# A change to a kernel

A Trainium2 kernel in raw Bass. Each change is traced through the code before it is run; then its result is given, and at the end why.

## The inputs

From the reference program:

~~~python
kernel_name = 'mk_hybrid_d1_jaxref_r8_67dea5'
~~~

The reference program's inputs, by name, type and shape:

~~~text
L0_attn_a_x: float32 [8, 512, 128]
L0_attn_a_Wi: float32 [128, 512]
L0_attn_a_bi: float32 [512]
L0_attn_a_Wx: float32 [256, 384]
L0_attn_a_bx: float32 [384]
L0_attn_a_Wdt: float32 [64, 256]
L0_attn_a_bdt: float32 [256]
L0_attn_a_A_log: float32 [256, 64]
L0_attn_a_Dp: float32 [256]
L0_attn_a_Wo: float32 [256, 128]
L0_attn_a_bo: float32 [128]
L0_attn_a_gamma: float32 [128]
L0_attn_a_beta: float32 [128]
L0_attn_b_Lambda_re: float32 [64]
L0_attn_b_Lambda_im: float32 [64]
L0_attn_b_B: float32 [64, 128, 2]
L0_attn_b_C: float32 [128, 64, 2]
L0_attn_b_D: float32 [128]
L0_attn_b_log_step: float32 [64, 1]
L0_ffn_Wg: float32 [128, 8]
L0_ffn_W1: float32 [8, 128, 256]
L0_ffn_W2: float32 [8, 128, 256]
L0_ffn_W3: float32 [8, 256, 128]
~~~

## The kernel

This version passes the check below. Parts that the changes do not touch are left out, as marked.

~~~python
from contextlib import ExitStack
import concourse.bass as bass
from concourse import mybir
ALU = mybir.AluOpType
ACT = mybir.ActivationFunctionType
F32 = mybir.dt.float32
BF16 = mybir.dt.bfloat16
I32 = mybir.dt.int32
AX_X = mybir.AxisListType.X
NB, L, D = 8, 512, 128
DI, NS = 256, 64
E, HID = 8, 256
TT = L // 128
PAIRS = DI // 2
HALF = PAIRS // 2
QUADS, PER_QUAD = 4, 16
EPS = 1e-5
LOWEST = -1e30
DUOS, DUO_HALF = PAIRS // 2, PAIRS // 4
# ... lines 20 to 30 stand in the diff
    return tile_at(m, 2 * e + 1) + 1 + Y_LAG
S5_AT = MOE_AT[1] + output_at(1, E - 1) + ADD_LAG + 1
# ... lines 33 to 45 stand in the diff
    (0, "H", "xnT"), (2, "G", "in0"), (3, "H", "in1"), (5, "G", "in2"), (6, "H", "in3"), (10, "G", "draw"),
    (11, "H", "Bp"), (12, "G", "C0"), (13, "H", "C1"), (16, "G", "dt0"), (17, "H", "dt1"))]
for _m, _s in MOE_AT.items():
    PE_STEPS += [(_s + tile_at(_m, _j), "post", "H", f"h{_m}_{_j}") for _j in range(2 * E)]
    PE_STEPS += [(_s + tile_at(_m, _j) + 1, "post", "G", f"g{_m}_{_j}") for _j in range(2 * E)]
    PE_STEPS += [(_s + output_at(_m, _e), "post", "Y", f"y{_m}_{_e}") for _e in range(E)]
PE_STEPS.sort(key=lambda s: (s[0], s[1] != "post"))
SLOT = {name: slot for slot, _, _, name in PE_STEPS}
BANK = {name: bank for _, _, bank, name in PE_STEPS}
# ... lines 55 to 59 left out
    return sorted([(MOE_AT[m], "lg", 0)] + [(MOE_AT[m] + tile_at(m, j), "h", j) for j in range(2 * E)]
                  + [(MOE_AT[m] + tile_at(m, j) + 1, "g", j) for j in range(2 * E)]
                  + [(MOE_AT[m] + output_at(m, e), "y", e) for e in range(E)], key=lambda s: s[0])
# ... lines 63 to 66 left out
class Turn:
    def __init__(self, b, pre, post, pres, posts):
        self.b, self.pre, self.post, self.pres, self.posts = b, pre, post, pres, posts
    def before(self, name):
        bank = BANK[name]
        steps = [s for s in PE_STEPS if s[2] == bank]
        per = {kind: sum(s[1] == kind for s in steps) for kind in ("pre", "post")}
        here = [s[3] for s in steps if (s[1] == "pre" and self.pre) or (s[1] == "post" and self.post)]
        return 1 + self.pres * per["pre"] + self.posts * per["post"] + here.index(name)
def both(one, other):
    left = [[next(g), g] for g in (one, other)]
    while left:
        first = min(left, key=lambda n: n[0])
# ... lines 80 to 85 stand in the diff
    todo = [[t, next(t, None)] for t in tasks]
    for slot in range(PAIRS if pair else 0):
        pair(slot)
        for t in todo:
            while t[1] is not None and t[1] <= slot:
                t[1] = next(t[0], None)
    while any(t[1] is not None for t in todo):
        t = min((t for t in todo if t[1] is not None), key=lambda t: t[1])
        t[1] = next(t[0], None)
def hybrid_kernel(nc, x, Wi, bi, Wx, bx, Wdt, bdt, A_log, Dp, Wo, bo, gamma, beta, Lre, Lim, SB, SC, SD, log_step,
                  Wg, W1, W2, W3, c_ident, c_sel, c_wsum, c_rev, u_rows, out):
    d_rows = nc.dram_tensor("d_rows", (NB, DI, L), F32, kind="Internal").ap()
    b_rows = nc.dram_tensor("b_rows", (NB, NS, L), F32, kind="Internal").ap()
    with ExitStack() as ctx:
        def sb(name, shape, dt=F32):
            return ctx.enter_context(nc.sbuf_tensor(name, shape, dt))
        def sem(name):
            return ctx.enter_context(nc.semaphore(name))
# ... lines 104 to 109 left out
        hbi = sb("hbi", [128, 4]); bxd = sb("bxd", [NS, 1]); bxb = sb("bxb", [NS, 1]); bxc = sb("bxc", [128, 2])
        bdts = sb("bdts", [128, 2]); dps_ = sb("dps_", [128, 2]); bcs = sb("bcs", [128, 3, D])
# ... lines 112 to 115 left out
        cosT = sb("cosT", [128, L]); sinT = sb("sinT", [128, L]); rT = sb("rT", [128, L]); sdt = sb("sdt", [128, 1])
        xnew = sb("xnew", [128, TT, D]); xn = sb("xn", [128, TT, D]); xnT = sb("xnT", [128, L])
        th = sb("th", [128, 2, L]); vh = sb("vh", [128, 2, L]); spa, du, dl = th, th, vh
        xs = sb("xs", [128, 2, L]); sres = sb("sres", [128, 2, L])
        draw = sb("draw", [NS, L]); btmp = sb("btmp", [NS, L]); cm = sb("cm", [128, 2, L])
        dr = sb("dr", [128, 2, QUADS, L]); ur = sb("ur", [128, 2, QUADS, L]); br = sb("br", [128, PER_QUAD, L])
        cg = sb("cg", [128, 2, L]); xd = sb("xd", [128, 2, L]); resa = sb("resa", [128, TT, D])
# ... lines 123 to 130 stand in the diff
        bb, cc = nrm[0:NS, :, :], x1[:, 0:2, :].rearrange("p j (c n) -> p j c n", c=2)
        zt = [tq[:, 0, :], tq[:, 1, :], sq[:, 0, :], sq[:, 1, :]]
        yT = zt[2]
        banks = {n: ctx.enter_context(nc.psum_tensor("bank" + n, [128, 512], F32)) for n in "HGY"}
        da = [ctx.enter_context(nc.psum_tensor(f"da{j}", [128, 2, 512], F32)) for j in range(D_RING)]
        ys = ctx.enter_context(nc.psum_tensor("ys", [128, 512], F32))
        filled = {n: sem("filled" + n) for n in "HGY"}
# ... lines 138 to 159 stand in the diff
            weave(None, [pre_a(Turn(-1, True, False, 0, 0))])
            scan(Turn(0, True, False, 1, 0))
# ... lines 162 to 165 left out
        def tasks_of(t, pre_a, post, extra=()):
            return ([post(t)] if t.post else []) + ([pre_a(t)] if t.pre else []) + list(extra)
        @block.sync
        def _(sp):
# ... lines 170 to 202 left out
            assert len(loaded) == EARLY_LOADS + LATE_LOADS
            def store_b(t):
                i = t.b + 1
# ... lines 206 to 214 stand in the diff
                sp.wait_ge(steps_stored[half], 32 * i + 32)
                sp.nop(nofuse=True)
                if not known(i, 1):
                    sp.wait_ge(decay_ready, PAIRS * (i - 1) + HALF * (half + 1))
                    sp.nop(nofuse=True)
                    sp.wait_ge(product_ready, DUOS * (i - 1) + DUO_HALF * (half + 1))
                    sp.nop(nofuse=True)
                for rows_, dst, landed in ((d_rows, dr, delta_in), (u_rows, ur, input_in)):
                    src = rows_[i, 128 * half:128 * half + 128, :].rearrange("(i q) t -> i (q t)", q=QUADS)
                    sp.dma_start(dst[:, half, :, :].rearrange("p q t -> p (q t)"), src.unsqueeze(1).to_broadcast([32, QUADS, QUADS * L])).then_inc(landed[half], 16)
            def load_b(i, chunk):
# ... lines 226 to 230 left out
                src = b_rows[i].rearrange("(j n) t -> j (n t)", j=QUADS)[:, PER_CHUNK * chunk * L:PER_CHUNK * (chunk + 1) * L]
                sp.dma_start(br[:, PER_CHUNK * chunk:PER_CHUNK * (chunk + 1), :].rearrange("p n t -> p (n t)"),
                             src.unsqueeze(0).to_broadcast([32, QUADS, PER_CHUNK * L])).then_inc(b_in[chunk], 16)
            def pre_a(t):
                i = t.b + 1
                first = known(t.b, 0)
                if not first:
                    yield PRE_AT - 14
                    sp.wait_ge(normed[0], 4 * i)
                    sp.nop(nofuse=True)
                    sp.dma_start(xnew[:, :, :], x[i].rearrange("(a p) c -> p a c", p=128)).then_inc(x_in, 16)
                yield SLOT["Bp"] + 4
                store_b(t)
                yield HALF + 18
# ... lines 245 to 255 stand in the diff
                    for chunk in (1, 2):
                        yield HALF + 18 + 16 * chunk
                        load_b(i, chunk)
            def post(t):
                c = t.b - 1
                yield 0
                if not known(c, 1):
                    sp.wait_ge(x_out, 16 * c)
                    sp.nop(nofuse=True)
                sp.dma_start(x1[:, :, :], x[c].rearrange("(a p) c -> p a c", p=128)).then_inc(residual_in, 16)
# ... lines 266 to 283 left out
        def _(pe):
# ... lines 285 to 298 left out
            nc.tensor.matmul(banks["H"][:, 0:3 * D], ones1, rows[:, :, :].rearrange("a n c -> a (n c)"),
                             start=True, stop=True).then_inc(rows_spread, 1)
            pe.wait_ge(setup_done, 1)
            def diagonal_setup():
                yield MATRICES_AT
                pe.wait_ge(late_loads, 16 * LATE_LOADS)
                pe.wait_ge(matrices_ready, 1)
                for j in range(4):
                    nc.tensor.transpose(banks["Y"][:, j * 64:(j + 1) * 64], bb[:, j, :], ident[0:64, 0:64])
                for j in range(2):
                    ins = nc.tensor.transpose(banks["Y"][:, 256 + j * 128:256 + (j + 1) * 128], cc[:, j, :, :].rearrange("h c p -> h (c p)"), ident[:, :])
                ins.then_inc(matrices_turned, 1)
            def pre_a(t):
# ... lines 312 to 315 left out
                for m in range(4):
                    yield SLOT[f"in{m}"]
                    p = claim(t, f"in{m}")
                    if m == 0:
                        pe.wait_ge(drained[BANK["xnT"]], t.before("xnT") + 1)
                    is_filled(t, f"in{m}", nc.tensor.matmul(p[:, :], wi[:, m * 128:(m + 1) * 128], xnT[:, :],
                                                            start=True, stop=True))
                for name, lhs in (("draw", lambda k: wx[:, k, 0:NS]), ("Bp", lambda k: wx[:, k, NS:2 * NS]),
                                  ("C0", lambda k: wx[:, k, 2 * NS:2 * NS + 128]),
                                  ("C1", lambda k: wx[:, k, 2 * NS + 128:2 * NS + 256])):
# ... lines 326 to 332 stand in the diff
                    is_filled(t, name, ins)
                for m in range(2):
                    yield SLOT[f"dt{m}"]
                    p = claim(t, f"dt{m}")
                    if m == 0:
                        pe.wait_ge(drained[BANK["draw"]], t.before("draw") + 1)
                    is_filled(t, f"dt{m}", nc.tensor.matmul(p[:, :], wdt[:, m * 128:(m + 1) * 128], draw[:, :],
                                                            start=True, stop=True))
            def moe(t, m):
# ... lines 342 to 346 left out
                for slot, name, n in moe_pe(m):
                    yield slot
                    if name == "lg":
                        p = claim(t, f"lg{m}")
                        for a in range(TT):
                            ins = nc.tensor.matmul(p[:, a * E:(a + 1) * E], nT[:, a * 128:(a + 1) * 128], wg[:, :],
# ... lines 353 to 357 left out
                                                                        nT[:, :], start=True, stop=True))
# ... lines 359 to 364 stand in the diff
                                                       w3[:, n, k, :], start=(k == 0), stop=(k == 1))
                        is_filled(t, f"y{m}_{n}", ins)
            def post(t):
# ... lines 368 to 374 stand in the diff
                                               start=(k == 0), stop=(k == 1))
                is_filled(t, "z", ins)
                yield from moe(t, 1)
                yield SLOT["uT"]
                pe.wait_ge(normed[3], 4 * c + 4)
                turn_tiles(t, "uT", lambda a: nrm[:, a, :])
                yield SLOT["P1"]
                for k, name in enumerate(("P1", "P2")):
                    p = claim(t, name)
                    if k == 0:
                        pe.wait_ge(drained[BANK["uT"]], t.before("uT") + 1)
                    is_filled(t, name, nc.tensor.matmul(p[:, :], mb[:, k, :], nT[:, :], start=True, stop=True))
                yield SLOT["s5"]
# ... lines 388 to 394 stand in the diff
                turn_tiles(t, "s5t", lambda a: yT[:, a * 128:(a + 1) * 128])
                yield from moe(t, 2)
            def scan(t):
                def sum_states(group):
                    n, half = group % PER_QUAD, group // PER_QUAD
                    pe.wait_ge(scanned, DUOS * t.b + 2 * group + 2)
                    if n == 0 and not known(32 * t.b + group, 1):
                        pe.wait_ge(ys_taken, 2 * t.b + half)
                    for q in range(QUADS):
                        ins = nc.tensor.matmul(ys[32 * q:32 * q + 32, :], wsum[:, :], h[:, (2 * group + q // 2) % H_RING, q % 2, :],
                                               start=(n == 0), stop=(n == PER_QUAD - 1))
                    ins.then_inc(summed, 1)
                def pair(k):
# ... lines 408 to 416 left out
        def _(act):
            A = nc.scalar.activation
            def got(t, name):
                act.wait_ge(filled[BANK[name]], t.before(name) + 1)
                return banks[BANK[name]]
            def copy_out(t, name, dst, src=None, func=ACT.Copy, **kw):
                p = got(t, name)
                A(dst, p[:, :] if src is None else src(p), func, **kw).then_inc(drained[BANK[name]], 1)
            act.wait_ge(loads, 16 * EARLY_LOADS)
            A(al[:, :, :], al[:, :, :], ACT.Exp).then_inc(setup_a, 1)
            act.wait_ge(setup_done, 1)
            def diagonal_setup():
                yield 1
                act.wait_ge(late_loads, 16 * LATE_LOADS)
                A(s5w[:, 0:1], s5p[:, 2:3], ACT.Exp).then_inc(diagonal_a, 1)
                yield 8
                act.wait_ge(angles_ready, 1)
# ... lines 434 to 453 stand in the diff
                if not known(i, 1):
                    act.wait_ge(b_stored, 16 * i)
                    act.wait_ge(gate_ready, 2 * i)
                copy_out(t, "Bp", btmp[:, :], lambda p: p[0:NS, :], ACT.Identity, bias=bxb[:, 0:1])
                for m in range(2):
                    yield SLOT[f"C{m}"] + 1
                    copy_out(t, f"C{m}", cm[:, m, :], None, ACT.Identity, bias=bxc[:, m:m + 1])
# ... lines 461 to 469 stand in the diff
                yield SLOT["dt1"] + 4
                act.wait_ge(exp_ready, i + 1)
                A(spa[:, :, :], spa[:, :, :], ACT.Ln, bias=one_col[:, 0:1]).then_inc(log_ready, 1)
            def moe(t, m):
# ... lines 474 to 476 left out
                for j in range(2 * E):
                    yield SLOT[f"h{m}_{j}"] + 1
                    p = got(t, f"h{m}_{j}")
# ... lines 480 to 493 stand in the diff
                    duo = k // 2
                    if k % HALF == 0:
                        act.wait_ge(delta_in[half], 16 * t.b + 16)
                    if k % 2 == 0 and not known(DUOS * t.b + duo, D_RING):
# ... lines 498 to 537 stand in the diff
                        return
                    half, n, q = tile_of(k)
                    duo = k // 2
# ... lines 541 to 543 left out
                        pool.wait_ge(b_in[n // PER_CHUNK], 16 * t.b + 16)
# ... lines 545 to 551 stand in the diff
        @block.vector
        def _(v):
            V = nc.vector
            step = [0]
            def got(t, name):
                v.wait_ge(filled[BANK[name]], t.before(name) + 1)
                return banks[BANK[name]]
            def drain(name, ins):
                ins.then_inc(drained[BANK[name]], 1)
# ... lines 561 to 576 left out
            chain(V.tensor_copy(bcs[:, :, :].rearrange("p n c -> p (n c)"), banks["H"][:, 0:3 * D]))
# ... lines 578 to 580 left out
            def diagonal_setup():
# ... lines 582 to 654 left out
                chain(V.tensor_scalar(rT[:, :], cosT[:, :], 0.0, er, ALU.mult, ALU.add))
                yield MATRICES_AT + 2
                v.wait_ge(matrices_turned, 1)
# ... lines 658 to 664 stand in the diff
                v.wait_ge(stats_ready[k], 4 * i + 4)
                v.nop(nofuse=True)
                for a in range(TT):
# ... lines 668 to 703 stand in the diff
            def take_sums(b, half, t, at):
                yield at
# ... lines 706 to 766 stand in the diff
                for slot, name, n in moe_v(m):
                    yield slot
                    if name == "h":
                        p = got(t, f"h{m}_{n}")
                        v.wait_ge(hidden_tanh_ready, 4 * E * c + 2 * E * (m - 1) + n + 1)
                        drain(f"h{m}_{n}", V.scalar_tensor_tensor(sq[:, n % 2, :], tq[:, n % 2, :], 1.0, p[:, :],
                                                                  ALU.add, ALU.mult))
                    elif name == "g":
                        p = got(t, f"g{m}_{n}")
                        v.wait_ge(drained[BANK[f"h{m}_{n}"]], t.before(f"h{m}_{n}") + 1)
                        if n >= 4:
                            v.wait_ge(filled["Y"], t.before(f"y{m}_{n // 2 - 2}") + 1)
# ... lines 779 to 789 stand in the diff
                        drain(f"y{m}_{n}", ins)
                v.wait_ge(added, n0 + (TT - 1) * E)
                v.wait_ge(drained["Y"], t.before(f"y{m}_{E - 1}") + 1)
            def post(t):
# ... lines 794 to 796 left out
                p = got(t, "z")
                v.wait_ge(res_ready, c + 1)
# ... lines 799 to 833 stand in the diff
                yield SLOT["s5t"] + 1
# ... lines 835 to 841 stand in the diff
                def pair(k):
                    if k % 2 == 0:
                        return
                    duo = k // 2
                    v.wait_ge(decay_ready, PAIRS * t.b + k + 1)
                    v.wait_ge(product_ready, DUOS * t.b + duo + 1)
                    if not known(DUOS * t.b + duo, H_RING):
                        v.wait_ge(summed, DUO_HALF * t.b + (duo - H_RING) // 2 + 1)
                    V.tensor_tensor_scan(h[:, duo % H_RING, :, :].rearrange("p a t -> p (a t)"),
# ... lines 851 to 857 stand in the diff
        'L0_attn_a_A_log', 'L0_attn_a_Dp', 'L0_attn_a_Wo', 'L0_attn_a_bo', 'L0_attn_a_gamma', 'L0_attn_a_beta',
# ... lines 859 to 883 left out
~~~

## The check

Each version is built for the chip and then run in the instruction-level simulator with its race detector on. The run must end, and the outputs must be finite and agree with the reference within bounds. A version can fail by a data race, a semaphore race, a deadlock, NaN or inf, wrong values, a read of memory that it has not written, or a refusal by the build. The simulator fills memory that was never written with NaN and refuses most reads of bytes that still belong to an earlier tile.

## Change 1, to the kernel above

~~~diff
--- before.py
+++ after.py
@@ -20,11 +20,11 @@
 D_RING, W_RING, H_RING = 2, 3, 4
 CHUNKS, PER_CHUNK = 4, 4
 SUM_AT = 6
-Y_LAG = 5
+Y_LAG = 4
 ADD_LAG = 1
 PI = 3.141592653589793
-MOE_AT = {1: 22, 2: 91}
-QUARTER_SLOTS = {1: 8, 2: 8}
+MOE_AT = {1: 26, 2: 92}
+QUARTER_SLOTS = {1: 7, 2: 7}
 def tile_at(m, j):
     return QUARTER_SLOTS[m] * j // 4
 def output_at(m, e):
@@ -33,13 +33,14 @@
 GATES_AT, RES_AT = 24, 36
 MATRICES_AT = 46
 PRE_AT = 61
-LN_AT = [PRE_AT - 8, 7, 13, S5_AT, MOE_AT[2] - 9]
-RSTD_LAG, NORM_LAG = 3, 5
-ROUTE = 17
+LN_AT = [PRE_AT - 8, 7, 17, S5_AT, MOE_AT[2] - 10]
+RSTD_LAG, NORM_LAG = 4, 6
+ROUTE = 14
 EARLY_LOADS, LATE_LOADS = 20, 15
+GAP_TILE = 2
 PE_STEPS = [
     (5, "post", "Y", "z"), (MOE_AT[1] - 1, "post", "Y", "x1T"), (MOE_AT[1], "post", "Y", "lg1"),
-    (S5_AT + 7, "post", "Y", "uT"), (S5_AT + 10, "post", "H", "P1"), (S5_AT + 10, "post", "G", "P2"),
+    (S5_AT + 8, "post", "Y", "uT"), (S5_AT + 10, "post", "H", "P1"), (S5_AT + 10, "post", "G", "P2"),
     (S5_AT + 17, "post", "H", "s5"), (S5_AT + 20, "post", "Y", "s5t"),
     (MOE_AT[2] - 2, "post", "Y", "x3T"), (MOE_AT[2], "post", "Y", "lg2"),
 ] + [(PRE_AT + _n, "pre", _b, _name) for _n, _b, _name in (
@@ -80,6 +81,8 @@
         yield first[0]
         first[0] = next(first[1], None)
         left = [n for n in left if n[0] is not None]
+def gap_of(p):
+    return p[:, 300:300 + TT]
 def known(n, below):
     return isinstance(n, int) and n < below
 def weave(pair, tasks):
@@ -123,8 +126,8 @@
         w = sb("w", [128, W_RING, 2, L]); h = sb("h", [128, H_RING, 2, L])
         y3 = sb("y3", [128, 2, L])
         z = sb("z", [128, TT, D]); x1 = sb("x1", [128, TT, D]); nrm = sb("nrm", [128, TT, D]); nT = sb("nT", [128, L])
-        bst = sb("bst", [128, 5, TT, 6]); bag = sb("bag", [128, 5, TT, 2]); var = sb("var", [128, 5, TT]); rs = sb("rs", [128, 5, TT])
-        lg = sb("lg", [128, TT, E]); rt = sb("rt", [128, 8, TT, E]); rc = sb("rc", [128, 8, TT])
+        bst = sb("bst", [128, 5, TT, 6]); bag = sb("bag", [128, 5, TT, 2]); var = sb("var", [128, 5, TT]); rs = sb("rs", [128, 5, TT]); nm = sb("nm", [128, 5, TT])
+        lg = sb("lg", [128, TT, E]); rt = sb("rt", [128, 6, TT, E]); rc = sb("rc", [128, 3, TT])
         tq = sb("tq", [128, 2, L]); sq = sb("sq", [128, 2, L]); aq = sb("aq", [128, 4, L])
         rows, ones1 = aq[0:1, 0, 0:3 * D].rearrange("a (n c) -> a n c", n=3), aq[0:1, 1, 0:128]
         sbt, sct = z[0:NS, 0:2, :].rearrange("p a c -> p (a c)").rearrange("p (h j) -> p h j", j=2), z[:, 2, :].rearrange("p (n j) -> p n j", j=2)
@@ -138,22 +141,22 @@
         drained = {n: sem("drained" + n) for n in "HGY"}
         loads = sem("loads"); late_loads = sem("late_loads"); x_in = sem("x_in"); residual_in = sem("residual_in"); x_out = sem("x_out")
         ones_ready = sem("ones_ready"); angles_ready = sem("angles_ready"); matrices_ready = sem("matrices_ready")
-        setup_done = sem("setup_done"); setup_chain = sem("setup_chain"); rows_spread = sem("rows_spread")
+        setup_done = sem("setup_done"); outputs_scaled = sem("outputs_scaled"); setup_chain = sem("setup_chain"); rows_spread = sem("rows_spread")
         matrices_turned = sem("matrices_turned"); setup_a = sem("setup_a"); diagonal_a = sem("diagonal_a")
         steps_stored = [sem("steps_stored0"), sem("steps_stored1")]; b_stored = sem("b_stored")
         delta_in = [sem("delta_in0"), sem("delta_in1")]; input_in = [sem("input_in0"), sem("input_in1")]
         b_in = [sem(f"b_in{c}") for c in range(CHUNKS)]
         decay_ready = sem("decay_ready"); product_ready = sem("product_ready")
         scanned = sem("scanned"); summed = sem("summed"); ys_taken = sem("ys_taken")
-        gate_ready = sem("gate_ready"); direct_ready = sem("direct_ready"); c_ready = sem("c_ready"); res_ready = sem("res_ready")
+        gate_ready = sem("gate_ready"); skip_ready = sem("skip_ready"); direct_ready = sem("direct_ready"); c_ready = sem("c_ready"); res_ready = sem("res_ready")
         stats_ready = [sem(f"stats_ready{k}") for k in range(5)]; moments_ready = [sem(f"moments_ready{k}") for k in range(5)]; variance_ready = [sem(f"variance_ready{k}") for k in range(5)]
         rstd_ready = [sem(f"rstd_ready{k}") for k in range(5)]; normed = [sem(f"normed{k}") for k in range(5)]
-        tanh_ready = sem("tanh_ready"); silu_ready = sem("silu_ready"); abs_ready = sem("abs_ready"); exp_ready = sem("exp_ready"); log_ready = sem("log_ready")
-        steps_ready = sem("steps_ready")
-        gated_ready = sem("gated_ready"); scaled_ready = sem("scaled_ready"); x1_ready = sem("x1_ready"); shifted_ready = sem("shifted_ready")
-        gap_ready = sem("gap_ready"); gap_exp_ready = sem("gap_exp_ready"); routed = sem("routed")
+        tanh_ready = sem("tanh_ready"); biased_ready = sem("biased_ready"); abs_ready = sem("abs_ready"); relu_ready = sem("relu_ready"); exp_ready = sem("exp_ready"); log_ready = sem("log_ready")
+        inputs_ready = sem("inputs_ready")
+        sums_gated = sem("sums_gated"); scaled_ready = sem("scaled_ready"); x1_ready = sem("x1_ready"); shifted_ready = sem("shifted_ready")
+        gap_ready = sem("gap_ready"); gap_tanh_ready = sem("gap_tanh_ready"); routed = sem("routed")
         hidden_tanh_ready = sem("hidden_tanh_ready"); added = sem("added")
-        turned_ready = sem("turned_ready"); diagonal_scanned = sem("diagonal_scanned"); real_ready = sem("real_ready"); imaginary_ready = sem("imaginary_ready")
+        sin_ready = sem("sin_ready"); turned_ready = sem("turned_ready"); diagonal_scanned = sem("diagonal_scanned"); real_ready = sem("real_ready")
         sequence_done = sem("sequence_done")
         block = ctx.enter_context(nc.Block())
         def turns(eng, pre_a, scan, post):
@@ -206,9 +209,13 @@
                 sp.wait_ge(drained[BANK["Bp"]], t.before("Bp") + 1)
                 sp.nop(nofuse=True)
                 sp.dma_start(b_rows[i], btmp[:, :]).then_inc(b_stored, 16)
-            def store_steps(i, half):
+            def store_steps(t, half):
+                i = t.b + 1
                 for n, rows_ in enumerate((d_rows, u_rows)):
-                    sp.wait_ge(steps_ready, 4 * i + 2 * half + n + 1)
+                    if n == 0:
+                        sp.wait_ge(drained[BANK[f"dt{half}"]], t.before(f"dt{half}") + 1)
+                    else:
+                        sp.wait_ge(inputs_ready, 2 * i + half + 1)
                     sp.nop(nofuse=True)
                     sp.dma_start(rows_[i, 128 * half:128 * half + 128, :].rearrange("(i q) t -> q i t", q=QUADS), (dl, du)[n][:, half, :]).then_inc(steps_stored[half], 16)
             def load_steps(i, half):
@@ -245,11 +252,11 @@
                 for chunk in range(CHUNKS if first else 1):
                     load_b(i, chunk)
                 yield SLOT["dt1"] + 10
-                store_steps(i, 0)
+                store_steps(t, 0)
                 yield SLOT["dt1"] + 12
                 load_steps(i, 0)
                 yield SLOT["dt1"] + 14
-                store_steps(i, 1)
+                store_steps(t, 1)
                 if first:
                     load_steps(i, 1)
                 else:
@@ -326,7 +333,8 @@
                     yield SLOT[name]
                     p = claim(t, name)
                     if name == "draw":
-                        pe.wait_ge(silu_ready, 4 * i + 2)
+                        for m in range(2):
+                            pe.wait_ge(drained[BANK[f"in{m}"]], t.before(f"in{m}") + 1)
                     o = p[0:NS, :] if name in ("draw", "Bp") else p[:, :]
                     for k in range(2):
                         ins = nc.tensor.matmul(o, lhs(k), xs[:, k, :], start=(k == 0), stop=(k == 1))
@@ -359,6 +367,8 @@
                     else:
                         p = claim(t, f"y{m}_{n}")
                         pe.wait_ge(drained[BANK[f"g{m}_{2 * n + 1}"]], t.before(f"g{m}_{2 * n + 1}") + 1)
+                        if n == 0:
+                            pe.wait_ge(outputs_scaled, 1)
                         for a in range(TT):
                             for k in range(2):
                                 ins = nc.tensor.matmul(p[:, a * 128:(a + 1) * 128], aq[:, (2 * n + k) % 4, a * 128:(a + 1) * 128],
@@ -368,7 +378,7 @@
                 c = t.b - 1
                 yield SLOT["z"]
                 p = claim(t, "z")
-                pe.wait_ge(gated_ready, 2 * c + 2)
+                pe.wait_ge(ys_taken, 2 * c + 2)
                 for a in range(TT):
                     for k in range(2):
                         ins = nc.tensor.matmul(p[:, a * 128:(a + 1) * 128], y3[:, k, a * 128:(a + 1) * 128], wo[:, k, :],
@@ -388,7 +398,7 @@
                 p = claim(t, "s5")
                 pe.wait_ge(real_ready, c + 1)
                 nc.tensor.matmul(p[:, :], mc[:, 0, :], zt[0], start=True, stop=False)
-                pe.wait_ge(imaginary_ready, c + 1)
+                pe.wait_ge(drained[BANK["P2"]], t.before("P2") + 1)
                 is_filled(t, "s5", nc.tensor.matmul(p[:, :], mc[:, 1, :], zt[1], start=False, stop=True))
                 yield SLOT["s5t"]
                 pe.wait_ge(drained[BANK["s5"]], t.before("s5") + 1)
@@ -434,20 +444,25 @@
                 A(s5w[:, 3:4], s5w[:, 2:3], ACT.Exp).then_inc(diagonal_a, 1)
                 A(s5w[:, 6:7], s5w[:, 4:5], ACT.Sin).then_inc(diagonal_a, 1)
                 A(s5w[:, 7:8], s5w[:, 5:6], ACT.Sin).then_inc(diagonal_a, 1)
+            def normalize(k, i, at, src, dst):
+                yield at + NORM_LAG
+                act.wait_ge(rstd_ready[k], 3 * i + 3)
+                for a in range(TT):
+                    A(dst[:, a, :], src[:, a, :], ACT.Identity, bias=nm[:, k, a:a + 1], scale=rs[:, k, a:a + 1]).then_inc(normed[k], 1)
             def pre_a(t):
                 i = t.b + 1
+                yield from normalize(0, i, LN_AT[0], xnew, xn)
                 yield SLOT["xnT"] + 1
                 copy_out(t, "xnT", xnT[:, :])
                 for m in range(4):
                     yield SLOT[f"in{m}"] + 1
                     p = got(t, f"in{m}")
                     if m >= 2:
-                        act.wait_ge(silu_ready, 4 * i + m - 1)
+                        act.wait_ge(drained[BANK[f"in{m - 2}"]], t.before(f"in{m - 2}") + 1)
                     elif not known(i, 1):
                         act.wait_ge(steps_stored[m], 32 * i)
                     A(th[:, m % 2, :], p[:, :], ACT.Tanh, bias=hbi[:, m:m + 1], scale=0.5).then_inc(tanh_ready, 1)
-                    A(vh[:, m % 2, :], p[:, :], ACT.Identity, bias=hbi[:, m:m + 1], scale=0.5)\
-                        .then_inc(drained[BANK[f"in{m}"]], 1)
+                    A(p[:, :], p[:, :], ACT.Identity, bias=hbi[:, m:m + 1], scale=0.5).then_inc(biased_ready, 1)
                 yield SLOT["draw"] + 1
                 copy_out(t, "draw", draw[:, :], lambda p: p[0:NS, :], ACT.Identity, bias=bxd[:, 0:1])
                 yield SLOT["Bp"] + 1
@@ -461,9 +476,9 @@
                 for m in range(2):
                     yield SLOT[f"dt{m}"] + 1
                     p = got(t, f"dt{m}")
-                    if m == 0:
-                        act.wait_ge(silu_ready, 4 * i + 4)
+                    act.wait_ge(drained[BANK[f"in{m + 2}"]], t.before(f"in{m + 2}") + 1)
                     A(spa[:, m, :], p[:, :], ACT.Abs, bias=bdts[:, m:m + 1]).then_inc(abs_ready, 1)
+                    A(p[:, :], p[:, :], ACT.Relu, bias=bdts[:, m:m + 1]).then_inc(relu_ready, 1)
                 yield SLOT["dt1"] + 2
                 act.wait_ge(abs_ready, 2 * i + 2)
                 A(spa[:, :, :], spa[:, :, :], ACT.Exp, scale=-1.0).then_inc(exp_ready, 1)
@@ -480,14 +495,26 @@
                     if j >= 2:
                         act.wait_ge(drained[BANK[f"h{m}_{j - 2}"]], t.before(f"h{m}_{j - 2}") + 1)
                     A(tq[:, j % 2, :], p[:, :], ACT.Tanh, scale=0.5).then_inc(hidden_tanh_ready, 1)
-                    if j == 2:
+                    if j == GAP_TILE:
                         act.wait_ge(gap_ready, 2 * c + m)
-                        A(rc[:, 5, :], rc[:, 4, :], ACT.Exp).then_inc(gap_exp_ready, 1)
+                        A(rc[:, 2, :], gap_of(banks[BANK[f"lg{m}"]]), ACT.Tanh, scale=0.5).then_inc(gap_tanh_ready, 1)
             def post(t):
+                c = t.b - 1
+                yield from normalize(1, c, LN_AT[1], z, nrm)
+                yield from normalize(2, c, LN_AT[2], x1, nrm)
                 yield from moe(t, 1)
+                yield from normalize(3, c, LN_AT[3], x1, nrm)
                 yield SLOT["uT"] + 1
                 copy_out(t, "uT", nT[:, :])
+                yield from normalize(4, c, LN_AT[4], x1, nrm)
                 yield from moe(t, 2)
+            def skips(t):
+                b = t.b
+                for half in range(2):
+                    yield GATES_AT + 3 * half
+                    if half == 0 and not known(b, 1):
+                        act.wait_ge(ys_taken, 2 * b)
+                    A(xd[:, half, :], xs[:, half, :], ACT.Copy, scale=dps_[:, half:half + 1]).then_inc(skip_ready, 1)
             def scan(t):
                 def pair(k):
                     half, n, q = tile_of(k)
@@ -498,40 +525,65 @@
                         act.wait_ge(scanned, DUOS * t.b + duo - D_RING + 1)
                     A(da[duo % D_RING][:, k % 2, 1:L], dr[:, half, q, 1:L], ACT.Exp,
                       scale=nega[:, QUADS * half + q, n:n + 1]).then_inc(decay_ready, 1)
-                weave(pair, tasks_of(t, pre_a, post, [diagonal_setup()] if known(t.b, 1) else []))
+                weave(pair, [skips(t)] + tasks_of(t, pre_a, post, [diagonal_setup()] if known(t.b, 1) else []))
             turns(act, pre_a, scan, post)
         @block.gpsimd
         def _(pool):
+            G = nc.gpsimd
             def rstd(k, i, at):
                 yield at
                 pool.wait_ge(variance_ready[k], i + 1)
-                nc.gpsimd.tensor_tensor(rs[:, k, :], var[:, k, :], mhalf[:, :], ALU.pow).then_inc(rstd_ready[k], 1)
+                G.tensor_tensor(rs[:, k, :], var[:, k, :], mhalf[:, :], ALU.pow).then_inc(rstd_ready[k], 1)
+                pool.wait_ge(rstd_ready[k], 3 * i + 1)
+                G.tensor_tensor(nm[:, k, :], bag[:, k, :, 0], rs[:, k, :], ALU.mult).then_inc(rstd_ready[k], 1)
+                pool.wait_ge(rstd_ready[k], 3 * i + 2)
+                G.tensor_scalar(nm[:, k, :], nm[:, k, :], -1.0, None, ALU.mult).then_inc(rstd_ready[k], 1)
             pool.wait_ge(loads, 16 * EARLY_LOADS)
+            pool.wait_ge(late_loads, 16 * LATE_LOADS)
+            flat3 = w3[:, :, :, :].rearrange('p e k c -> p (e k c)')
+            G.tensor_scalar(flat3, flat3, 0.25, None, ALU.mult).then_inc(outputs_scaled, 1)
             pool.wait_ge(setup_done, 1)
             def pre_a(t):
-                yield from rstd(0, t.b + 1, LN_AT[0] + RSTD_LAG)
+                i = t.b + 1
+                yield from rstd(0, i, LN_AT[0] + RSTD_LAG)
+                for half in range(2):
+                    yield SLOT["dt1"] + 11 + 2 * half
+                    if half == 0:
+                        for m in range(4):
+                            pool.wait_ge(drained[BANK[f"in{m}"]], t.before(f"in{m}") + 1)
+                    pool.wait_ge(drained[BANK[f"dt{half}"]], t.before(f"dt{half}") + 1)
+                    G.tensor_tensor(du[:, half, :], dl[:, half, :], xs[:, half, :], ALU.mult).then_inc(inputs_ready, 1)
             def post(t):
                 c = t.b - 1
                 yield from rstd(1, c, LN_AT[1] + RSTD_LAG)
                 pool.wait_ge(residual_in, 16 * c + 16)
-                nc.gpsimd.tensor_tensor(x1[:, :, :], x1[:, :, :], bcs[:, 2:3, :].to_broadcast([128, TT, D]), ALU.add).then_inc(shifted_ready, 1)
-                for k in range(2, 5):
-                    yield from rstd(k, c, LN_AT[k] + RSTD_LAG)
+                G.tensor_tensor(x1[:, :, :], x1[:, :, :], bcs[:, 2:3, :].to_broadcast([128, TT, D]), ALU.add).then_inc(shifted_ready, 1)
+                yield LN_AT[1] + NORM_LAG + 3
+                pool.wait_ge(normed[1], 4 * c + 4)
+                G.tensor_tensor(nrm[:, :, :], nrm[:, :, :], bcs[:, 1:2, :].to_broadcast([128, TT, D]), ALU.mult).then_inc(scaled_ready, 1)
+                pool.wait_ge(scaled_ready, c + 1)
+                pool.wait_ge(shifted_ready, c + 1)
+                G.tensor_tensor(x1[:, :, :], nrm[:, :, :], x1[:, :, :], ALU.add).then_inc(x1_ready, 1)
+                yield from rstd(2, c, LN_AT[2] + RSTD_LAG)
+                yield from rstd(3, c, LN_AT[3] + RSTD_LAG)
+                yield from rstd(4, c, LN_AT[4] + RSTD_LAG)
             def gates(t):
                 b = t.b
                 for half in range(2):
-                    yield GATES_AT + 2 + 3 * half
+                    yield GATES_AT + 3 + 3 * half
                     if half == 0:
                         if not known(b, 1):
-                            pool.wait_ge(gated_ready, 2 * b)
-                        pool.wait_ge(silu_ready, 4 * b + 4)
+                            pool.wait_ge(ys_taken, 2 * b)
                         pool.wait_ge(c_ready, b + 1)
-                    nc.gpsimd.tensor_tensor(cg[:, half, :], cm[:, half, :], sres[:, half, :], ALU.mult).then_inc(gate_ready, 1)
+                    G.tensor_tensor(cg[:, half, :], cm[:, half, :], sres[:, half, :], ALU.mult).then_inc(gate_ready, 1)
+                    yield GATES_AT + 4 + 3 * half
+                    pool.wait_ge(skip_ready, 2 * b + half + 1)
+                    G.tensor_tensor(xd[:, half, :], xd[:, half, :], sres[:, half, :], ALU.mult).then_inc(direct_ready, 1)
                 yield RES_AT
                 if t.post:
                     pool.wait_ge(x1_ready, b)
                 pool.wait_ge(normed[0], 4 * b + 4)
-                nc.gpsimd.tensor_tensor(resa[:, :, :], xn[:, :, :], bcs[:, 0:1, :].to_broadcast([128, TT, D]), ALU.add).then_inc(res_ready, 1)
+                G.tensor_tensor(resa[:, :, :], xn[:, :, :], bcs[:, 0:1, :].to_broadcast([128, TT, D]), ALU.add).then_inc(res_ready, 1)
             def scan(t):
                 def pair(k):
                     if k % 2:
@@ -545,7 +597,7 @@
                     freed = before_in_ring(duo, W_RING)
                     if not known(DUOS * t.b + freed, 0):
                         pool.wait_ge(scanned, DUOS * t.b + freed + 1)
-                    nc.gpsimd.tensor_tensor(w[:, duo % W_RING, :, :], ur[:, half, q:q + 2, :],
+                    G.tensor_tensor(w[:, duo % W_RING, :, :], ur[:, half, q:q + 2, :],
                                             br[:, n:n + 1, :].to_broadcast([128, 2, L]), ALU.mult).then_inc(product_ready, 1)
                 weave(pair, [gates(t)] + tasks_of(t, pre_a, post))
             turns(pool, pre_a, scan, post)
@@ -658,7 +710,7 @@
                 chain(V.tensor_copy(mb[:, :, :].rearrange("p n c -> p (n c)"), banks["Y"][:, 0:256]))
                 chain(V.tensor_copy(mc[:, :, :].rearrange("p n c -> p (n c)"), banks["Y"][:, 256:512]))
                 v.sem_inc(drained["Y"], 1)
-            def layer_norm(k, i, at, src, dst):
+            def moments(k, i, at, src):
                 yield at
                 for a in range(TT):
                     ins = V.bn_stats(bst[:, k, a, :], src[:, a, :]).then_inc(stats_ready[k], 1)
@@ -668,36 +720,25 @@
                     ins = V.bn_aggr(bag[:, k, a, :], bst[:, k, a, :]).then_inc(moments_ready[k], 1)
                 v.wait_ge(moments_ready[k], 4 * i + 4)
                 V.tensor_scalar(var[:, k, :], bag[:, k, :, 1], EPS, None, ALU.add).then_inc(variance_ready[k], 1)
-                yield at + NORM_LAG
-                v.wait_ge(rstd_ready[k], i + 1)
-                for a in range(TT):
-                    V.tensor_scalar(dst[:, a, :], src[:, a, :], bag[:, k, a, 0:1], rs[:, k, a:a + 1],
-                                    ALU.subtract, ALU.mult).then_inc(normed[k], 1)
             def pre_a(t):
                 i = t.b + 1
                 yield LN_AT[0]
                 v.wait_ge(x_in, 16 * i + 16)
-                yield from layer_norm(0, i, LN_AT[0], xnew, xn)
+                yield from moments(0, i, LN_AT[0], xnew)
                 for m in range(4):
                     yield SLOT[f"in{m}"] + 2
+                    if m == 0 and not known(i, 1):
+                        v.wait_ge(gate_ready, 2 * i)
+                        v.wait_ge(direct_ready, 2 * i)
                     v.wait_ge(tanh_ready, 4 * i + m + 1)
-                    v.wait_ge(drained[BANK[f"in{m}"]], t.before(f"in{m}") + 1)
+                    v.wait_ge(biased_ready, 4 * i + m + 1)
                     dst = xs[:, m, :] if m < 2 else sres[:, m - 2, :]
-                    V.scalar_tensor_tensor(dst, th[:, m % 2, :], 1.0, vh[:, m % 2, :], ALU.add, ALU.mult).then_inc(silu_ready, 1)
+                    drain(f"in{m}", V.scalar_tensor_tensor(dst, th[:, m % 2, :], 1.0, banks[BANK[f"in{m}"]][:, :], ALU.add, ALU.mult))
                 for m in range(2):
-                    yield SLOT[f"dt{m}"] + 2
-                    p = got(t, f"dt{m}")
-                    v.wait_ge(abs_ready, 2 * i + m + 1)
-                    drain(f"dt{m}", V.tensor_scalar(dl[:, m, :], p[:, :], bdts[:, m:m + 1], 0.0, ALU.add, ALU.max))
-                for half in range(2):
-                    yield SLOT["dt1"] + 7 + 2 * half
+                    yield SLOT["dt1"] + 7 + 2 * m
+                    v.wait_ge(relu_ready, 2 * i + m + 1)
                     v.wait_ge(log_ready, i + 1)
-                    v.wait_ge(drained[BANK[f"dt{half}"]], t.before(f"dt{half}") + 1)
-                    V.tensor_tensor(dl[:, half, :], dl[:, half, :], spa[:, half, :], ALU.add).then_inc(steps_ready, 1)
-                    yield SLOT["dt1"] + 8 + 2 * half
-                    v.wait_ge(steps_ready, 4 * i + 2 * half + 1)
-                    v.wait_ge(silu_ready, 4 * i + half + 1)
-                    V.tensor_tensor(du[:, half, :], dl[:, half, :], xs[:, half, :], ALU.mult).then_inc(steps_ready, 1)
+                    drain(f"dt{m}", V.tensor_tensor(dl[:, m, :], spa[:, m, :], banks[BANK[f"dt{m}"]][:, :], ALU.add))
                 for m in range(2):
                     v.wait_ge(drained[BANK[f"C{m}"]], t.before(f"C{m}") + 1)
                 v.sem_inc(c_ready, 1)
@@ -706,61 +747,51 @@
                 v.wait_ge(summed, PAIRS // 4 * b + HALF // 4 * (half + 1))
                 v.wait_ge(gate_ready, 2 * b + half + 1)
                 v.wait_ge(direct_ready, 2 * b + half + 1)
-                if not known(2 * b + half, 1):
-                    v.wait_ge(gated_ready, 2 * b + half)
                 if half == 0 and t.post:
                     v.wait_ge(filled[BANK["z"]], t.before("z") + 1)
-                V.tensor_tensor(y3[:, half, :], ys[:, :], cg[:, half, :], ALU.mult).then_inc(ys_taken, 1)
+                V.tensor_tensor(ys[:, :], ys[:, :], cg[:, half, :], ALU.mult).then_inc(sums_gated, 1)
                 yield at + 1
-                v.wait_ge(ys_taken, 2 * b + half + 1)
-                V.tensor_tensor(y3[:, half, :], y3[:, half, :], xd[:, half, :], ALU.add).then_inc(gated_ready, 1)
-            def pre_b(t):
-                b = t.b
-                yield GATES_AT
-                v.wait_ge(silu_ready, 4 * b + 4)
-                for half in range(2):
-                    if half:
-                        yield GATES_AT + 3
-                    V.scalar_tensor_tensor(xd[:, half, :], xs[:, half, :], dps_[:, half:half + 1], sres[:, half, :],
-                                           ALU.mult, ALU.mult).then_inc(direct_ready, 1)
+                v.wait_ge(sums_gated, 2 * b + half + 1)
+                V.tensor_tensor(y3[:, half, :], ys[:, :], xd[:, half, :], ALU.add).then_inc(ys_taken, 1)
             def routing(t, m):
                 c = t.b - 1
                 yield SLOT[f"lg{m}"] + 1
                 p = got(t, f"lg{m}")
-                drain(f"lg{m}", V.tensor_copy(lg[:, :, :].rearrange("p a e -> p (a e)"), p[:, 0:TT * E]))
-                v.wait_ge(drained[BANK[f"lg{m}"]], t.before(f"lg{m}") + 1)
                 done = [0]
                 r0 = ROUTE * (2 * c + m - 1)
                 def link(ins):
                     done[0] += 1
                     ins.then_inc(routed, 1)
                     v.wait_ge(routed, r0 + done[0])
-                R = lambda n: rt[:, n, :, :]
-                def bc(n):
-                    return rc[:, n, :].unsqueeze(2).to_broadcast([128, TT, E])
+                def R(n):
+                    if n in (1, 3, 5):
+                        return rt[:, n, :, :]
+                    return p[:, TT * E * (n + 1):TT * E * (n + 2)].rearrange("p (a e) -> p a e", e=E)
+                largest = [rc[:, 0, :], p[:, 256:256 + TT], rc[:, 1, :]]
+                spread = lambda ap: ap.unsqueeze(2).to_broadcast([128, TT, E])
                 revb = rev[:, :].unsqueeze(1).to_broadcast([128, TT, E])
-                src = lg[:, :, :]
+                logits = p[:, 0:TT * E].rearrange("p (a e) -> p a e", e=E)
+                src = logits
                 for n in range(2):
-                    link(V.tensor_reduce(rc[:, n, :], src, AX_X, ALU.max))
-                    link(V.tensor_tensor(R(0), src, bc(n), ALU.is_equal))
+                    link(V.tensor_reduce(largest[n], src, AX_X, ALU.max))
+                    link(V.tensor_tensor(R(0), src, spread(largest[n]), ALU.is_equal))
                     link(V.tensor_tensor(R(0), R(0), revb, ALU.mult))
                     yield SLOT[f"lg{m}"] + 2 + 2 * n
-                    link(V.tensor_reduce(rc[:, 2 + n, :], R(0), AX_X, ALU.max))
-                    link(V.tensor_tensor(R(1 + n), R(0), bc(2 + n), ALU.is_equal))
+                    link(V.tensor_reduce(largest[2], R(0), AX_X, ALU.max))
+                    link(V.tensor_tensor(R(1 + n), R(0), spread(largest[2]), ALU.is_equal))
                     if n == 0:
-                        link(V.scalar_tensor_tensor(R(3), R(1), LOWEST, lg[:, :, :], ALU.mult, ALU.add))
+                        link(V.scalar_tensor_tensor(R(3), R(1), LOWEST, logits, ALU.mult, ALU.add))
                         src = R(3)
                         yield SLOT[f"lg{m}"] + 3
-                V.tensor_tensor(rc[:, 4, :], rc[:, 1, :], rc[:, 0, :], ALU.subtract).then_inc(gap_ready, 1)
+                V.tensor_tensor(gap_of(p), largest[1], largest[0], ALU.subtract).then_inc(gap_ready, 1)
+                link(V.tensor_tensor(R(4), R(2), R(1), ALU.subtract))
+                link(V.tensor_tensor(R(5), R(2), R(1), ALU.add))
                 yield SLOT[f"lg{m}"] + 6
-                v.wait_ge(gap_exp_ready, 2 * c + m)
-                link(V.tensor_scalar(rc[:, 6, :], rc[:, 5, :], 1.0, 2.0, ALU.add, ALU.mult))
-                link(V.reciprocal(rc[:, 6, :], rc[:, 6, :]))
-                link(V.tensor_tensor(rc[:, 7, :], rc[:, 6, :], rc[:, 5, :], ALU.mult))
-                link(V.tensor_tensor(R(4), R(1), bc(6), ALU.mult))
-                link(V.tensor_tensor(R(5), R(2), bc(7), ALU.mult))
-                link(V.tensor_tensor(R(4), R(4), R(5), ALU.add))
-                assert done[0] == ROUTE
+                v.wait_ge(gap_tanh_ready, 2 * c + m)
+                link(V.tensor_tensor(R(4), R(4), spread(rc[:, 2, :]), ALU.mult))
+                drain(f"lg{m}", V.tensor_tensor(rt[:, 0, :, :], R(4), R(5), ALU.add))
+                v.wait_ge(drained[BANK[f"lg{m}"]], t.before(f"lg{m}") + 1)
+                assert done[0] == ROUTE, done[0]
             def moe_tiles(t, m):
                 c = t.b - 1
                 n0 = (TT - 1) * E * (2 * c + m - 1)
@@ -779,11 +810,13 @@
                         drain(f"g{m}_{n}", V.tensor_tensor(aq[:, n % 4, :], sq[:, n % 2, :], p[:, :], ALU.mult))
                     else:
                         p = got(t, f"y{m}_{n}")
+                        if n == 0:
+                            v.wait_ge(drained[BANK[f"lg{m}"]], t.before(f"lg{m}") + 1)
                         if n >= 1:
                             v.wait_ge(added, n0 + (TT - 1) * n)
                             v.wait_ge(drained["Y"], t.before(f"y{m}_{n - 1}") + 1)
                         for a in range(TT):
-                            ins = V.scalar_tensor_tensor(x1[:, a, :], p[:, a * 128:(a + 1) * 128], rt[:, 4, a, n:n + 1],
+                            ins = V.scalar_tensor_tensor(x1[:, a, :], p[:, a * 128:(a + 1) * 128], rt[:, 0, a, n:n + 1],
                                                          x1[:, a, :], ALU.mult, ALU.add)
                             if a < TT - 1:
                                 ins.then_inc(added, 1)
@@ -799,35 +832,29 @@
                 drain("z", V.tensor_tensor(z[:, :, :].rearrange("p a c -> p (a c)"), p[:, :],
                                            resa[:, :, :].rearrange("p a c -> p (a c)"), ALU.add))
                 v.wait_ge(drained[BANK["z"]], t.before("z") + 1)
-                yield from layer_norm(1, c, LN_AT[1], z, nrm)
-                yield LN_AT[1] + NORM_LAG + 1
-                v.wait_ge(normed[1], 4 * c + 4)
-                V.tensor_tensor(nrm[:, :, :], nrm[:, :, :], bcs[:, 1:2, :].to_broadcast([128, TT, D]), ALU.mult).then_inc(scaled_ready, 1)
-                yield LN_AT[1] + NORM_LAG + 1
-                v.wait_ge(scaled_ready, c + 1)
-                v.wait_ge(shifted_ready, c + 1)
-                V.tensor_tensor(x1[:, :, :], nrm[:, :, :], x1[:, :, :], ALU.add).then_inc(x1_ready, 1)
+                yield from moments(1, c, LN_AT[1], z)
+                yield LN_AT[2]
                 v.wait_ge(x1_ready, c + 1)
-                yield from layer_norm(2, c, LN_AT[2], x1, nrm)
+                yield from moments(2, c, LN_AT[2], x1)
                 yield from both(moe_tiles(t, 1), routing(t, 1))
                 flat = lambda ap: ap[:, :, :].rearrange("p a c -> p (a c)")
-                yield from layer_norm(3, c, LN_AT[3], x1, nrm)
+                yield from moments(3, c, LN_AT[3], x1)
                 yield SLOT["P1"] + 1
                 p1, p2 = got(t, "P1"), got(t, "P2")
                 drain("P1", V.tensor_tensor(zt[2], p1[:, :], cosT[:, :], ALU.mult))
-                drain("P2", V.tensor_tensor(zt[3], p2[:, :], sinT[:, :], ALU.mult))
+                V.tensor_tensor(p2[:, :], p2[:, :], sinT[:, :], ALU.mult).then_inc(sin_ready, 1)
                 yield SLOT["P1"] + 2
                 v.wait_ge(drained[BANK["P1"]], t.before("P1") + 1)
-                v.wait_ge(drained[BANK["P2"]], t.before("P2") + 1)
-                V.tensor_tensor(zt[2], zt[2], zt[3], ALU.add).then_inc(turned_ready, 1)
+                v.wait_ge(sin_ready, c + 1)
+                V.tensor_tensor(p2[:, :], zt[2], p2[:, :], ALU.add).then_inc(turned_ready, 1)
                 yield SLOT["P1"] + 3
                 v.wait_ge(turned_ready, c + 1)
-                V.tensor_tensor_scan(zt[3], rT[:, :], zt[2], 0.0, ALU.mult, ALU.add).then_inc(diagonal_scanned, 1)
+                V.tensor_tensor_scan(p2[:, :], rT[:, :], p2[:, :], 0.0, ALU.mult, ALU.add).then_inc(diagonal_scanned, 1)
                 yield SLOT["P1"] + 4
                 v.wait_ge(diagonal_scanned, c + 1)
-                V.tensor_tensor(zt[0], zt[3], cosT[:, :], ALU.mult).then_inc(real_ready, 1)
+                V.tensor_tensor(zt[0], p2[:, :], cosT[:, :], ALU.mult).then_inc(real_ready, 1)
                 yield SLOT["P1"] + 5
-                V.tensor_tensor(zt[1], zt[3], sinT[:, :], ALU.mult).then_inc(imaginary_ready, 1)
+                drain("P2", V.tensor_tensor(zt[1], p2[:, :], sinT[:, :], ALU.mult))
                 yield SLOT["s5"] + 1
                 p = got(t, "s5")
                 drain("s5", V.scalar_tensor_tensor(yT[:, :], nT[:, :], sdt[:, 0:1], p[:, :], ALU.mult, ALU.add))
@@ -835,7 +862,7 @@
                 p = got(t, "s5t")
                 drain("s5t", V.tensor_tensor(flat(x1), flat(x1), p[:, :], ALU.add))
                 v.wait_ge(drained[BANK["s5t"]], t.before("s5t") + 1)
-                yield from layer_norm(4, c, LN_AT[4], x1, nrm)
+                yield from moments(4, c, LN_AT[4], x1)
                 yield from both(moe_tiles(t, 2), routing(t, 2))
                 v.sem_inc(sequence_done, 1)
             def scan(t):
@@ -851,7 +878,7 @@
                                          da[duo % D_RING][:, :, :].rearrange("p a t -> p (a t)"),
                                          w[:, duo % W_RING, :, :].rearrange("p a t -> p (a t)"), 0.0,
                                          ALU.mult, ALU.add).then_inc(scanned, 1)
-                weave(pair, [pre_b(t), take_sums(t.b, 0, t, HALF + SUM_AT - 1)]
+                weave(pair, [take_sums(t.b, 0, t, HALF + SUM_AT - 1)]
                       + tasks_of(t, pre_a, post, [diagonal_setup()] if known(t.b, 1) else []))
             turns(v, pre_a, scan, post)
 _INS = ['L0_attn_a_x', 'L0_attn_a_Wi', 'L0_attn_a_bi', 'L0_attn_a_Wx', 'L0_attn_a_bx', 'L0_attn_a_Wdt', 'L0_attn_a_bdt',
~~~

### Trace

1. The diff in order.
- Constants: `Y_LAG` 4, `MOE_AT` {26, 92}, `QUARTER_SLOTS` 7, `LN_AT`, `RSTD_LAG` 4, `NORM_LAG` 6, `ROUTE` 14, `GAP_TILE`, and `uT` at S5_AT+8.
- `gap_of`: columns 300:304 of a bank.
- Buffers: `nm` added, `rt` and `rc` smaller, `vh` now only `dl`.
- Semaphores: `outputs_scaled`, `skip_ready`, `biased_ready`, `relu_ready`, `inputs_ready`, `sums_gated`, `gap_tanh_ready`, `sin_ready` added; others removed.
- sync: `store_steps` waits on `drained` of dt or on `inputs_ready`.
- PE: draw waits on in0/in1 drains, y0 on `outputs_scaled`, z on `ys_taken`, s5 on the P2 drain.
- ScalarE: `normalize`, in-place Identity and Relu in banks G/H, gap Tanh, `skips`.
- GpSimd: `nm`, w3 scaling, `du`, nrm scaling and x1, `xd` times `sres`.
- VectorE: `moments`, silu from PSUM, dl from PSUM, gating inside `ys`, routing inside bank Y, the S5 chain inside P2's bank.

2. Slot numbers. tile_at(1,15) = 7*15//4 = 26. output_at(1,7) = 26+1+4 = 31. S5_AT = 26+31+1+1 = 59. So uT is at 67, P1 and P2 at 69, s5 at 76, s5t at 79. The pre steps keep PRE_AT = 61: xnT 61, in0 63, in1 64, in2 66, in3 67, draw 71, Bp 72, C0 73, C1 74, dt0 77, dt1 78.
Bank G order in a full turn, after the g1 tiles: in0, in2, P2 (69), draw (71), C0, dt0, then g2_0 at 93. Bank H, after the h1 tiles: xnT, in1, in3, P1 (69), Bp, C1, s5, dt1, then h2_0 at 92.

3. Routing arithmetic. Links: n=0 gives 3+2+1 = 6, n=1 gives 5 (11), R(4) and R(5) make 13, and the tanh multiply makes 14 = `ROUTE`. The last add uses the drain. With T = tanh(gap/2), (R2+R1)+(R2-R1)*T gives 1-T for the first expert and 1+T for the second, twice the softmax weights. w3 times 0.25 makes half weights, matching the old `2.0` factor in the denominator. Values agree.

4. Operand legality in routing. The Trainium skill's PSUM page says that VectorE may take at most one tensor input from PSUM. R(1), R(3), R(5) are SBUF; R(0), R(2), R(4) are PSUM. R(0)=src==largest: n=0 logits (PSUM) with rc0 (SBUF); n=1 R(3) (SBUF) with column 256 (PSUM). R(4)=R(2)-R(1), one PSUM. R(4)*rc2, one. R(4)+R(5), one. The scan takes rT from SBUF and p2 from PSUM. `ys*cg` and `ys+xd`: one each. No GpSimd operand shown is in PSUM. Legal.

5. Column overlap: R(0) 32:64, R(2) 96:128, R(4) 160:192, largest 256:260, gap 300:304. These are disjoint. Does anything share bank Y unordered? ScalarE reads the gap after `gap_ready`, while VectorE goes on with `link(V.tensor_tensor(R(4), ...))` and `R(5)`, both reading bank Y, before `v.wait_ge(gap_tanh_ready, ...)`. The bytes are disjoint, but the bank and quadrants are the same and nothing orders the two engines. On silicon this can collide. It stays a possible finding, since overlap depends on timing and on how coarsely it is judged.

6. Norms. For k=0, i=0, rstd increments reach 1, 2, 3 and ScalarE waits for 3; for i=1, 4, 5, 6 and a wait for 6. Next-round overwrites of `rs` and `nm` at k=0 follow x_in, which waits `normed[0]` 4*i. For k=1, pool waits `normed[1]` before `x1_ready`, which gates resa and so the next z. For k=2, `x1_ready` gates the moments, and pool waits for normed[1] before adding. These close.

7. y3 and ys. `sums_gated` 2b+half+1 precedes the add; `ys_taken` then frees ys and announces y3. PE group 16 with n=0 waits `ys_taken` 2b+1, made at vector slot 70. Vector reaches slot 70 after duo 34, which needs summed group 15, so no cycle here.

8. in tiles. `drain(f"in{m}")` now comes from VectorE at slot +2: in0 65, in1 66, in2 68, in3 69. PE in2 (66) needs in0 (65); in3 (67) needs in1 (66); P1 (69) needs in3's drain at vector slot 69. Vector slot 69 needs decay 69, and ScalarE has no task between uT's copy at 68 and draw's at 72 that needs PE past 69. This closes. The dt tiles are held to vector slots 85 and 87, before 92 and 93.

9. P2. Before, the bank was drained at SLOT["P1"]+1. Now p2 holds the product, the sum and the scan, and the drain is `drain("P2", V.tensor_tensor(zt[1], p2[:, :], sinT...))` after `yield SLOT["P1"] + 5`, slot 74. Does the next user of G wait for that? draw is at 71 with `p = claim(t, name)`. The body of `claim` is left out, but `before("draw")` counts P2 as its predecessor in G. A claim that skipped this drain would instead overwrite the live p2.

10. Who does vector slot 74 need? `weave` calls pair(slot) before the slot's tasks. Pair(73) is odd, duo 36, and waits `v.wait_ge(decay_ready, PAIRS * t.b + k + 1)` = 128b+74. Its summed wait is (36-4)//2+1 = 17, group 16. The printed lines leave PE's exact slot for it out, but this is not needed below.

11. Who gives decay 74? ScalarE's pair(73), one increment per pair. At slot 72 ScalarE runs pair(72), then the pre task `yield SLOT["draw"] + 1` = 72 with `copy_out(t, "draw", ...)`, whose `got` waits filled[G] for draw. That stands before pair(73) on the same in-order engine.

12. The circle in turn b=1, the first with both pre and post: PE at draw waits for P2's drain; VectorE issues that drain only after pair(73), which waits for decay 128+74 = 202; ScalarE has made 128+73 = 201 and waits for draw filled; PE fills draw only after the claim. No other increment of `drained["G"]` stands in between, since in2 is already counted. Turns -1 and 0 have no post, so they pass this place.

13. Did the old slots avoid it? Old tile_at(1,15) = 30, output_at = 36, S5_AT = 60, P2 at 70 and drained at vector slot 71. That needs pair(71), decay 72, made before ScalarE's wait at 72. The change moves the release from 71 to 74, past the point ScalarE can reach.

14. Startup. Pool now waits `late_loads` before `setup_done`. Whether the late loads depend on pool lies in lines left out. This stays open and is not needed.

15. Weighing. The circle of step 12 holds on every schedule in turn 1, given the usual claim. The bank Y overlap of step 5 comes earlier in the same turn but depends on timing or on a bank-wide check, so a bank conflict is the main alternative. The forecast is a hang.

Verdict before the run: it deadlocks (chance of passing: 4 in 100).

### Result

The version failed with a data race.

~~~text
PsumBankConflict: PSUM bank conflict (core 0): Activation READ(bankY) and the earlier DVE WRITE(bankY) both use PSUM bank 2, partitions 0-31, and nothing orders them: the earlier instruction is DVE instruction #285 and engine Activation is only synchronized with DVE instructions through #284.
Prior Instruction I-5378 : DVE TensorTensor out=[dt.float32@bankY_set+160:[[512, 128], [1, 32]]] in=[dt.float32@bankY_set+96:[[512, 128], [1, 32]], dt.float32@rt_set+32:[[192, 128], [1, 32]]] op=AluOpType.subtract  update:S[routed]++1
Current Instruction I-2753 : ACT Activation wait:S[gap_ready]>=R[Activation_tmp_2750] out=[dt.float32@rc_set+8:[[12, 128], [1, 4]]] in=[dt.float32@bankY_set+300:[[512, 128], [1, 4]], 0, 0.5, 0] func=ActivationFunctionType.Tanh  update:S[gap_tanh_ready]++1
~~~

## Trying a fix

Step 5 found this: DVE #285, reading columns 96 and writing 160 of `bankY`, follows `gap_ready`, while the Activation reading column 300 is synchronized through #284. A repair must publish the gap after both R(2) readers. Step 12's `P2` circle needs its drain by vector slot 72.

~~~diff
--- before.py
+++ after.py
@@ -784,7 +784,7 @@
                         src = R(3)
                         yield SLOT[f"lg{m}"] + 3
-                V.tensor_tensor(gap_of(p), largest[1], largest[0], ALU.subtract).then_inc(gap_ready, 1)
                 link(V.tensor_tensor(R(4), R(2), R(1), ALU.subtract))
                 link(V.tensor_tensor(R(5), R(2), R(1), ALU.add))
+                V.tensor_tensor(gap_of(p), largest[1], largest[0], ALU.subtract).then_inc(gap_ready, 1)
                 yield SLOT[f"lg{m}"] + 6
                 v.wait_ge(gap_tanh_ready, 2 * c + m)
@@ -851,8 +851,8 @@
                 v.wait_ge(turned_ready, c + 1)
                 V.tensor_tensor_scan(p2[:, :], rT[:, :], p2[:, :], 0.0, ALU.mult, ALU.add).then_inc(diagonal_scanned, 1)
-                yield SLOT["P1"] + 4
+                yield SLOT["P1"] + 3
                 v.wait_ge(diagonal_scanned, c + 1)
                 V.tensor_tensor(zt[0], p2[:, :], cosT[:, :], ALU.mult).then_inc(real_ready, 1)
-                yield SLOT["P1"] + 5
+                yield SLOT["P1"] + 3
                 drain("P2", V.tensor_tensor(zt[1], p2[:, :], sinT[:, :], ALU.mult))
                 yield SLOT["s5"] + 1
~~~

Both links finish before the gap is issued, and VectorE touches bank Y next only after `gap_tanh_ready`; `ROUTE` stays 14. The P2 drain moves to slot 72, where VectorE has needed only decay 72, which ScalarE makes before its draw copy. The remaining risk is another wait circle or race later in turn 1, since claim and `moe_v` are not printed. A pass is more likely than not. Chance of passing: 72 in 100.

The patched version passed the check.

The run confirms the cure in the simulator; it was not run on a chip. The patch gives up the overlap of the Tanh with `R(4)` and `R(5)`. "A repair must publish the gap after both R(2) readers" is too strong: a gap kept in SBUF, as before the change, would also keep ScalarE out of bank Y. No run tested the gap hunk or the `P2` hunks alone, and "needs its drain by vector slot 72" rests on the left-out `claim` and on `P2` staying in bank G. "has needed only decay 72" leaves out pair(71)'s `product_ready` and `summed` waits.

## Why change 1 failed

Two engines that use one PSUM bank in the same 32-partition quadrant need an order, disjoint bytes or not. The conflict message names the bank, partitions 0-31 and the missing order, and the Trainium skill's page "PSUM — Partial Sum Buffer" gives the rule by bank × quadrant. The wait inside `link` holds VectorE alone. Before the change the logits were copied to `lg`, and the gap and its exponential stayed in `rc`, all in SBUF.

A chip can be harmed: that page measured a ScalarE read overlapping a VectorE write as `PSUM_COLLISION`, with colliding readers mostly getting wrong data. It needs an overlap in time; not run here.

The trace in hindsight. Step 5 found the right pair but left it as "a possible finding, since overlap depends on timing". The check reports accesses that nothing orders, so the missing wait was already decisive. Step 5 also left out that the `R(4)` instruction writes bank Y, and that write is the access the message names.

Step 15 then ranked the later hang above it. VectorE's routing 1 starts at slot 27 (`lg1` is at 26) and reaches the gap and `R(4)` at slot 30, while the hang sits at slot 71, so the race is met first in the same turn.

Step 8 is off by one: pair(69) needs decay 70, not 69. It still closes, since ScalarE makes it before slot 72.

The circle of steps 9 to 13 recounts correctly, 202 needed against 201 made, so a hang is likely behind the race, given the usual `claim`; no run showed it. The patched version does not have it: the last three steps of the S5 chain run at slot 72, so the drain of `P2` comes before pair(73).

To carry over. When a scratch value handed to another engine moves into a PSUM bank, check every later access to that bank in the same quadrants, by the producer or any other engine, until the consumer's semaphore comes back, disjoint columns included. An unordered pair there fails on every schedule of an order-based check, so rank it by how early it is met.
